# A change to a kernel

A Trainium2 kernel in raw Bass. Each change is traced through the code before it is run; then its result is given, and at the end why.

## The inputs

From the reference program:

~~~python
kernel_name = 'mk_sandwich_d1_jaxref_r8_2d8a92'
~~~

The reference program's inputs, by name, type and shape:

~~~text
L0_attn_x: float32 [2, 1024, 128]
L0_attn_w_in: float32 [384, 128]
L0_attn_kernel_offsets: float32 [16, 16]
L0_attn_kernel_amplitudes: float32 [16, 16]
L0_attn_kernel_sharpness: float32 [16, 16]
L0_ffn_ln1_w: float32 [128]
L0_ffn_ln1_b: float32 [128]
L0_ffn_w_qkv: float32 [128, 384]
L0_ffn_w_proj: float32 [128, 128]
L0_ffn_ln2_w: float32 [128]
L0_ffn_ln2_b: float32 [128]
L0_ffn_gate_w: float32 [128, 8]
L0_ffn_gate_b: float32 [8]
L0_ffn_w1: float32 [8, 128, 512]
L0_ffn_w2: float32 [8, 512, 128]
~~~

## The kernel

This version passes the check below. Parts that the changes do not touch are left out, as marked.

~~~python
import concourse.bass as bass
from concourse import mybir
from contextlib import ExitStack
import numpy as np
def sandwich_kernel(nc, x, w_in, offsets, amplitudes, sharpness, ln1_w, ln1_b, w_qkv, w_proj,
                    ln2_w, ln2_b, gate_w, gate_b, w1, w2, out):
    fp32, bf16 = mybir.dt.float32, mybir.dt.bfloat16
    ALU, ACT, AX = mybir.AluOpType, mybir.ActivationFunctionType, mybir.AxisListType
    B, L, D = x.shape
    P = 128
    T = B * L
    TT = T // P
    H = offsets.shape[0]
    NK = offsets.shape[1]
    DH = D // H
    SCALE = float(np.float32(1.0) / np.sqrt(np.float32(DH)))
    EPS = 1e-5
    E, _, HID = w1.shape
    HC = HID // P
    U = B * H
    QB = L // P
    N = 512
    G = T // N
    TG = N // P
    LEAST = -3.0e38
    PAIRS = H // 2
    KR = 7 * DH
    QK_DMAS = 8
# ... lines 29 to 34 stand in the diff
    LAST = NS - 4 * (BODIES - 1)
    tokens_dram = nc.dram_tensor("tokens", (T, D), fp32, kind="Internal").ap()
    moe_dram = nc.dram_tensor("moe_out", (T + NS * P, D), fp32, kind="Internal").ap()
    qp_dram = [nc.dram_tensor(f"q_parts{a}", (H, DH, 3, T), bf16, kind="Internal").ap() for a in range(2)]
# ... lines 39 to 44 stand in the diff
        def sem(name):
            return ctx.enter_context(nc.semaphore(name))
        x_res = sb("x_res", [P, TT, D])
        y_res = sb("y_res", [P, TT, D])
        norm = sb("norm", [P, TT, D])
        feat = sb("feat", [P, T])
        v_nat = sb("v_nat", [P, TT, D])
        q_rows = sb("q_rows", [P, 2, T], bf16)
# ... lines 53 to 68 stand in the diff
        at = [0]
        def inside(n):
            at[0] += n
# ... lines 72 to 87 left out
        w_moe = sb("w_moe", [P, E, 2 * HID])
# ... lines 89 to 92 left out
        ident = sb("ident", [P, P])
        ident_b = sb("ident_b", [P, P], bf16)
# ... lines 95 to 97 left out
        meanvar = sb("meanvar", [P, TT, 2])
        std = sb("std", [P, TT])
# ... lines 100 to 106 stand in the diff
        max_rows = sb("max_rows", [3 * QB, 2, P], bf16)
        gate = sb("gate", [P, TT, E])
        gate_max = sb("gate_max", [P, TT, 1])
        onehot = sb("onehot", [P, TT + 1, E], bf16)
        before = sb("before", [P, P], bf16)
# ... lines 112 to 138 left out
        bank = ctx.enter_context(nc.psum_tensor("bank", [P, 8, N], fp32))
        SA = [bank[:, 0:2, :], bank[:, 2:4, :]]
        SB = [bank[:, 4, :], bank[:, 5, :]]
        AV = [bank[:, 6, :], bank[:, 7, :]]
# ... lines 143 to 148 left out
        moe_loaded = sem("moe_loaded")
        consts_ready = sem("consts_ready")
        pool_step = sem("pool_step")
# ... lines 152 to 157 stand in the diff
        bias_exp = sem("bias_exp")
        bias_mm = sem("bias_mm")
        bias_out = sem("bias_out")
# ... lines 161 to 179 left out
        part_lo = [sem(f"part{a}_lo") for a in range(2)]
        v_evac = [sem(f"v{a}_evac") for a in range(2)]
# ... lines 182 to 193 stand in the diff
        av_done = [sem(f"av{a}_done") for a in range(2)]
        o_ready = [sem(f"o{a}_ready") for a in range(2)]
# ... lines 196 to 206 stand in the diff
        gate_mm = sem("gate_mm")
        gate_step = sem("gate_step")
# ... lines 209 to 227 left out
        out_ready = sem("out_ready")
# ... lines 229 to 240 stand in the diff
        def dve_tiles_before(n):
            return n * TT - act_tiles_before(n)
        def norm_group_out(eng, n, g):
            eng.wait_ge(ln_out_dve, dve_tiles_before(n) + (g + 1) * (TG - ACT_TILES[n]))
            eng.wait_ge(ln_out_act, act_tiles_before(n) + (g + 1) * ACT_TILES[n])
        WARM = 12
        MAX_AT = 2
        max_t = [bank[0:3 * QB, 6 + n, L // 4:L // 4 + P // 2].bitcast(bf16) for n in range(2)]
        AU = 2
# ... lines 250 to 252 left out
        def _(sp):
# ... lines 254 to 270 left out
            def store_parts(a, groups):
                for g in groups:
# ... lines 273 to 276 left out
                    sp.wait_ge(part_lo[a], 2 * g + 2)
                    for t in range(3):
                        sp.dma_start(kp_dram[a][:, t, :, cols], parts[:, 1, t, cols]).then_inc(parts_stored[a], 16)
                    if a == 0 and g == 0:
# ... lines 281 to 287 stand in the diff
                    ring = (q_ring, k_ring)[s][slot]
                    one = (qp_dram, kp_dram)[s][a][bass.ds(h, 1), 0, 0, lo:hi]
                    pairs = ([[0, 2], [T, 3 * DH]], [[T, 2 * DH], [0, 3]])[s]
                    last = (qp_dram[a][bass.ds(h, 1), :, 0, lo:hi], kp_dram[a][bass.ds(h, 1), 2, :, lo:hi])[s]
                    for f in range(2):
                        sp.dma_start(ring[f * HP:f * HP + 6 * DH, lo:hi],
                                     bass.AP(one.tensor, one.offset, pairs + [[1, hi - lo]])).then_inc(loaded, 16)
                        sp.dma_start(ring[f * HP + 6 * DH:f * HP + KR, lo:hi],
                                     last.rearrange("o d n -> (o d) n")).then_inc(loaded, 16)
            def first_rows(a):
                store_parts(a, range(G // 2))
# ... lines 299 to 355 stand in the diff
                sp.dma_start(token_tiles[:, g * TG:(g + 1) * TG, :], norm[:, g * TG:(g + 1) * TG, :]).then_inc(tokens_stored, 16)
            sp.wait_ge(y_scattered, 16 * NS)
# ... lines 358 to 366 left out
        def _(pool):
            steps = [0]
            def chain(ins):
                steps[0] += 1
                ins.then_inc(pool_step, 1)
                pool.wait_ge(pool_step, steps[0])
# ... lines 373 to 380 left out
            chain(nc.gpsimd.affine_select(out=amp_sel[:], in_=amp_sel[:], compare_op=ALU.is_ge, fill=0.0, base=0,
                                          pattern=[[P, 2], [-NK, VM]], channel_multiplier=1))
            nc.gpsimd.affine_select(out=amp_sel[:], in_=amp_sel[:], compare_op=ALU.is_ge, fill=0.0,
                                    base=NK - 1, pattern=[[-P, 2], [NK, VM]], channel_multiplier=-1).then_inc(mask_ready, 1)
            pool.wait_ge(ident_ready, 2)
# ... lines 386 to 394 stand in the diff
            chain(nc.gpsimd.memset(onehot[:], 0.0))
            chain(nc.gpsimd.memset(ones_b[:], 1.0))
            chain(nc.gpsimd.affine_select(out=before[:], in_=ones_b[:], compare_op=ALU.is_gt, fill=0.0, base=0,
                                          pattern=[[1, P]], channel_multiplier=-1))
# ... lines 399 to 406 left out
            pool.sem_inc(moe_consts_ready, 1)
            def v_of(a, h, slot, wait):
                if wait:
                    pool.wait_ge(av_done[a], B * (h - 1))
# ... lines 411 to 459 stand in the diff
                    pool.wait_ge(slot_t_mm, j - 3)
# ... lines 461 to 476 left out
        def _(act):
# ... lines 478 to 508 left out
            for t in range(2):
                act.wait_ge(bias_sq, t + 1)
                nc.scalar.activation(bias_e[:, t, :], bias_e[:, t, :], ACT.Exp,
                                     scale=neg_sharp[:, t:t + 1]).then_inc(bias_exp, 1)
            def evacuate(a, u, slot, wait):
                act.wait_ge(av_done[a], u + 1)
                if wait:
# ... lines 516 to 569 stand in the diff
                nc.scalar.activation(feat[:, g * N:(g + 1) * N], bank[:, g, :], ACT.Identity, scale=ln_par[:, 2:3],
                                     bias=ln_par[:, 3:4]).then_inc(feat_ready, 1)
# ... lines 572 to 585 left out
        def _(dve):
# ... lines 587 to 645 left out
            def scale_unit(a, u, h, b, slot):
                out_t = AV[slot][:, L // 4:L // 2].rearrange("p (s c m) -> p c s m", s=2, c=4)
                dve.wait_ge(unit_t_mm[a], u + 1)
                dve.sem_inc(past_wait_dve, 1)
                nc.vector.reciprocal(recip[:, slot], out_t[:, :, :, DH]).then_inc(unit_recip[a], 1)
                dve.wait_ge(unit_recip[a], u + 1)
                dve.sem_inc(past_wait_dve, 1)
# ... lines 653 to 690 stand in the diff
                dve.wait_ge(unit_scaled[0], U - 1 if g < G // 2 else U)
            norm_stats(1, norm, last_units)
            def add_x(g, ts):
                nc.vector.tensor_tensor(x_res[:, ts, :], x_res[:, ts, :], norm[:, ts, :], ALU.add).then_inc(x_added[0], 1)
# ... lines 695 to 697 left out
            norm_stats(3, y_res, lambda g: norm_group_out(dve, 2, g))
            norm_apply(3, y_res, norm)
# ... lines 700 to 734 stand in the diff
                    scale_unit(1, U - 1, H - 1, B - 1, B - 1)
# ... lines 736 to 745 left out
            def chain(ins):
                n[0] += 1
                ins.then_inc(gate_step, 1)
                dve.wait_ge(gate_step, n[0])
# ... lines 750 to 790 left out
            chain(nc.vector.tensor_tensor(ended[:], spread_ap(end_tile[:, :, :], [0, NS], [1, E]),
                                          spread_ap(tile_no[:, :], [1, NS], [0, E]), ALU.is_le))
            chain(nc.vector.tensor_reduce(expert_f[:], ended[:], AX.X, ALU.add))
# ... lines 794 to 800 stand in the diff
                if not first:
                    dve.wait_ge(down_mm, j - 3)
                    dve.sem_inc(past_wait_dve, 1)
# ... lines 804 to 847 left out
        def _(pe):
# ... lines 849 to 894 left out
            def to_natural(a, u, slot, wait, maxima=False):
                pe.wait_ge(o_ready[a], u + 1)
# ... lines 897 to 903 stand in the diff
                ins.then_inc(unit_t_mm[a], 1)
            def scores_a(slot, head_slot, b, qb, f):
                rows = slice(f * HP, f * HP + KR)
                return nc.tensor.matmul(SA[slot][:, f, :], q_ring[head_slot][rows, b * L + qb * P:b * L + (qb + 1) * P],
                                        k_ring[head_slot][rows, b * L + f * N:b * L + (f + 1) * N], start=True, stop=True)
            def weigh_v(a, ul, kb, last_inc):
                head_slot, b = (ul // B) % 2, ul % B
                W = L // 4
                for c in range(4):
                    ins = nc.tensor.matmul(AV[ul % 2][VM * c:VM * (c + 1), 0:W], v_ring[:, head_slot, b * QB + kb, :],
                                           prob[:, ul % 2, kb, c * W:(c + 1) * W], start=(kb == 0), stop=(kb == QB - 1),
                                           tile_position=(0, VM * c))
                if last_inc:
                    ins.then_inc(av_done[a], 1)
            def before_av(a, i, ul, guard_bank):
                u = 4 * i + ul
                if ul % 2 == 0:
                    pe.wait_ge(v_ready[a], 2 * i + ul // 2 + 1)
                if guard_bank:
# ... lines 923 to 972 stand in the diff
            keep_warm(WARM)
            transposes(1, norm, lambda g: norm_group_out(pe, 3, g))
            pe.wait_ge(weights_loaded, 16 * 8)
# ... lines 976 to 1039 stand in the diff
                        ins = nc.tensor.transpose(bank[:, g % 2, tt * P:(tt + 1) * P], norm[:, g * TG + tt, :], ident[:])
                    ins.then_inc(tp_done, 1)
# ... lines 1042 to 1137 left out
    shape = inputs['L0_attn_x'].shape
# ... lines 1139 to 1142 left out
~~~

## The check

Each version is built for the chip and then run in the instruction-level simulator with its race detector on. The run must end, and the outputs must be finite and agree with the reference within bounds. A version can fail by a data race, a semaphore race, a deadlock, NaN or inf, wrong values, a read of memory that it has not written, or a refusal by the build. The simulator fills memory that was never written with NaN and refuses most reads of bytes that still belong to an earlier tile.

## Change 1, to the kernel above

~~~diff
--- before.py
+++ after.py
@@ -29,6 +29,7 @@
     HP = P // 2
     UB = 8
     TAW = 2 * L - P
+    SKW = 2 * L - 32
     VM = 32
     NS = (T - E) // P + E
     BODIES = -(-NS // 4)
@@ -39,6 +40,7 @@
     kp_dram = [nc.dram_tensor(f"k_parts{a}", (H, 3, DH, T), bf16, kind="Internal").ap() for a in range(2)]
     maxima_dram = nc.dram_tensor("maxima_rows", (2, 3 * QB, P), bf16, kind="Internal").ap()
     bias_dram = nc.dram_tensor("bias_rows", (H, 2 * L), fp32, kind="Internal").ap()
+    bp_dram = nc.dram_tensor("bias_parts", (H, 3, 2 * L), bf16, kind="Internal").ap()
     with ExitStack() as ctx:
         def sb(name, shape, dt=fp32):
             return ctx.enter_context(nc.sbuf_tensor(name, shape, dt))
@@ -53,16 +55,18 @@
         k_rows = sb("k_rows", [P, 2, T], bf16)
         tables = sb("tables", [P, 4096])
         bias_tab = tables[:, 0:2 * TAW].rearrange("p (s c) -> p s c", s=2)
-        more_rows = tables[:, 0:2 * T].bitcast(bf16).rearrange("p (o s n) -> p o s n", o=2, s=2)
+        more_rows = sb("more_rows", [P, 2, 2, T], bf16)
+        skew = feat[:, :].bitcast(bf16).rearrange("p (s c) -> p s c", s=2)
+        no_use = [y_res[:, n * TG:(n + 1) * TG, :].rearrange("p t d -> p (t d)").bitcast(bf16) for n in range(2)]
         q_ring = [q_rows[:, 0], q_rows[:, 1], more_rows[:, 0, 0], more_rows[:, 0, 1]]
         k_ring = [k_rows[:, 0], k_rows[:, 1], more_rows[:, 1, 0], more_rows[:, 1, 1]]
-        NT = 4
-        logit = sb("logit", [P, NT, L])
         prob_mem = sb("prob_mem", [P, 2 * QB * L])
         prob = prob_mem[:, :].rearrange("p (s k q) -> p s k q", s=2, k=QB)
         bias_e = prob_mem[:, 0:4096].rearrange("p (t n) -> p t n", t=2)
         rel_pos = prob_mem[:, 4096:6144]
         bias_row = prob_mem[:, 6144:6144 + N]
+        bias_rest = prob_mem[:, 6144 + N:6144 + 2 * N]
+        bias_parts = prob_mem[:, 7168:7168 + 3 * N // 2].bitcast(bf16).rearrange("p (t n) -> p t n", t=3)
         parts = prob_mem[:, 8192:14336].bitcast(bf16).rearrange("p (s t n) -> p s t n", s=2, t=3)
         rest = prob_mem[:, 14336:16384].rearrange("p (r s n) -> p r s n", r=2, s=2)
         WE = 2 * HID
@@ -100,7 +104,7 @@
         rstd = sb("rstd", [P, TT])
         shift_by = sb("shift_by", [P, TT])
         recip = sb("recip", [P, 2, 4, 2])
-        row_max = sb("row_max", [P, QB])
+        flip = sb("flip", [96, 32], bf16)
         unit_max = sb("unit_max", [P, 2, QB])
         max_rest = sb("max_rest", [P, 2, QB])
         max_parts = sb("max_parts", [P, 2, 3 * QB], bf16)
@@ -152,6 +156,7 @@
         ident_ready = sem("ident_ready")
         mask_ready = sem("mask_ready")
         ones_ready = sem("ones_ready")
+        flip_ready = sem("flip_ready")
         sharp_ready = sem("sharp_ready")
         amp_ready = sem("amp_ready")
         bias_sq = sem("bias_sq")
@@ -182,12 +187,12 @@
         parts_stored = [sem(f"parts{a}_stored") for a in range(2)]
         first_loaded = [sem(f"first{a}_loaded") for a in range(2)]
         qk_loaded = [[sem(f"qk{a}_loaded{s}") for s in range(4)] for a in range(2)]
-        kb_minus = sem("kb_minus")
+        bias_split = sem("bias_split")
+        bias_parts_stored = sem("bias_parts_stored")
+        skew_loaded = [sem(f"skew_loaded{s}") for s in range(2)]
         tab_loaded = [sem(f"tab_loaded{s}") for s in range(2)]
         sa_done = [sem(f"sa{a}_done") for a in range(2)]
         max_done = [sem(f"max{a}_done") for a in range(2)]
-        shift_dve = sem("shift_dve")
-        shift_act = sem("shift_act")
         sb_done = [sem(f"sb{a}_done") for a in range(2)]
         exp_done = [sem(f"exp{a}_done") for a in range(2)]
         v_ready = [sem(f"v{a}_ready") for a in range(2)]
@@ -196,11 +201,11 @@
         unit_t_mm = [sem(f"unit{a}_t_mm") for a in range(2)]
         unit_recip = [sem(f"unit{a}_recip") for a in range(2)]
         unit_scaled = [sem(f"unit{a}_scaled") for a in range(2)]
-        split_step = sem("split_step")
-        max_t_mm = sem("max_t_mm")
-        max_copied = sem("max_copied")
-        mrow_stored = sem("mrow_stored")
-        mrow_loaded = [sem(f"mrow_loaded{s}") for s in range(2)]
+        split_step = [sem(f"split{a}_step") for a in range(2)]
+        max_t_mm = [sem(f"max{a}_t_mm") for a in range(2)]
+        max_copied = [sem(f"max{a}_copied") for a in range(2)]
+        mrow_stored = [sem(f"mrow{a}_stored") for a in range(2)]
+        mrow_loaded = [[sem(f"mrow{a}_loaded{s}") for s in range(2)] for a in range(2)]
         proj_mm = sem("proj_mm")
         proj_added = sem("proj_added")
         x_added = [sem(f"x_added_{e}") for e in ("dve", "pool")]
@@ -229,12 +234,6 @@
         out_stored = sem("out_stored")
         past_wait_dve = sem("past_wait_dve")
         past_wait_pool = sem("past_wait_pool")
-        SHIFT_BY = "ADADADAD"
-        shift_sem = {"D": shift_dve, "A": shift_act}
-        def shift_count(i, l):
-            who = SHIFT_BY[l % QB]
-            per_body = 4 * SHIFT_BY.count(who)
-            return i * per_body + sum(SHIFT_BY[m % QB] == who for m in range(l + 1))
         ACT_TILES = (1, 2, 2, 1, 1, 2)
         def act_tiles_before(n):
             return G * sum(ACT_TILES[:n])
@@ -281,7 +280,8 @@
                         store_bias()
                     if a == 0 and g == 1:
                         sp.wait_ge(bias_stored, 16 * 4)
-                        table_of(0, 0)
+                        for half in range(2):
+                            table_of(0, 0, half)
                 sp.wait_ge(parts_stored[a], 16 * 4 * (groups[-1] + 1))
             def rows_of(a, h, slot, loaded, which=(0, 1), lo=0, hi=T):
                 for s in which:
@@ -299,57 +299,70 @@
                 rows_of(a, 0, 0, first_loaded[a], lo=0, hi=L)
                 store_parts(a, range(G // 2, G))
                 rows_of(a, 0, 0, qk_loaded[a][0], lo=L, hi=T)
-            def table_of(h, slot):
-                row = bias_dram[bass.ds(h, 1), 0:TAW]
-                src = bass.AP(row.tensor, row.offset, [[1, P], [1, TAW]])
-                sp.dma_start(bias_tab[:, slot, :], src).then_inc(tab_loaded[slot], 16)
+            def table_of(h, slot, half):
+                row = bias_dram[bass.ds(h, 1), half * HP:half * HP + TAW]
+                src = bass.AP(row.tensor, row.offset, [[1, HP], [1, TAW]])
+                sp.dma_start(bias_tab[half * HP:(half + 1) * HP, slot, :], src).then_inc(tab_loaded[slot], 16)
+            def skew_of(h, slot):
+                row = bp_dram[bass.ds(h, 1), 0, 0:SKW]
+                src = bass.AP(row.tensor, row.offset, [[2 * L, 3], [1, 32], [1, SKW]])
+                sp.dma_start(skew[0:96, slot, 0:SKW], src).then_inc(skew_loaded[slot], 16)
+            def experts_of(e):
+                sp.dma_start(w_moe[:, e, 0:HID], w1[e]).then_inc(moe_loaded, 16)
+                sp.dma_start(w_moe[:, e, HID:2 * HID].rearrange("p (c d) -> p c d", c=HC),
+                             w2[e].rearrange("(c p) d -> p c d", p=P)).then_inc(moe_loaded, 16)
             sp.wait_ge(ones_ready, 1)
             first_rows(0)
             rows_of(0, 1, 1, qk_loaded[0][1])
-            table_of(1, 1)
-            sp.dma_start(w_moe[:, :, 0:HID], w1.rearrange("e d n -> d e n")).then_inc(moe_loaded, 16)
-            for e in range(E):
-                sp.dma_start(w_moe[:, e, HID:2 * HID].rearrange("p (c d) -> p c d", c=HC),
-                             w2[e].rearrange("(c p) d -> p c d", p=P)).then_inc(moe_loaded, 16)
-            def pair1(i):
-                for hl in range(2):
-                    h = 2 * i + hl
-                    sp.wait_ge(sa_done[0], QB * B * (h + 1))
-                    rows_of(0, h + 2, hl, qk_loaded[0][hl])
-                    sp.wait_ge(max_done[0], QB * B * (h + 1))
-                    table_of(h + 2, hl)
-            pair1(0)
-            with sp.Fori(1, PAIRS - 1) as i:
-                pair1(i)
-            first_rows(1)
-            rows_of(1, 1, 1, qk_loaded[1][1])
-            def maxima_of(u, ul):
-                sp.wait_ge(max_copied, u + 1)
+            for half in range(2):
+                table_of(1, 1, half)
+            sp.wait_ge(bias_split, 4)
+            for c in range(4):
+                sp.dma_start(bp_dram[:, :, c * N:(c + 1) * N], bias_parts[VM * c:VM * c + H]).then_inc(bias_parts_stored, 16)
+            sp.wait_ge(bias_parts_stored, 16 * 4)
+            sp.wait_ge(v_evac[0], G)
+            for h in range(2):
+                skew_of(h, h)
+            def maxima_of(a, u, ul):
+                sp.wait_ge(max_copied[a], u + 1)
                 head_slot, b = (ul // B) % 4, ul % B
-                sp.dma_start(maxima_dram[ul % 2], max_rows[:, ul % 2, :]).then_inc(mrow_stored, 16)
-                sp.wait_ge(mrow_stored, 16 * (u + 1))
+                sp.dma_start(maxima_dram[ul % 2], max_rows[:, ul % 2, :]).then_inc(mrow_stored[a], 16)
+                sp.wait_ge(mrow_stored[a], 16 * (u + 1))
                 maxima = maxima_dram[ul % 2].rearrange("(p q) c -> p (q c)", p=3)
                 for f in range(2):
                     sp.dma_start(q_ring[head_slot][f * HP + KR:f * HP + KR + 3, b * L + f * N:b * L + (f + 1) * N],
-                                 maxima[:, f * N:(f + 1) * N]).then_inc(mrow_loaded[ul % 2], 16)
-            sp.wait_ge(kb_minus, 2)
-            rows_of(1, 2, 2, qk_loaded[1][2])
-            maxima_of(0, 0)
-            rows_of(1, 3, 3, qk_loaded[1][3])
-            def body2(i, first=False, last=False):
-                for ul in range(UB):
-                    u = UB * i + ul
-                    if not (last and ul == UB - 1):
-                        maxima_of(u + 1, ul + 1)
-                    if not (first and ul < B) and not (last and ul >= B):
+                                 maxima[:, f * N:(f + 1) * N]).then_inc(mrow_loaded[a][ul % 2], 16)
+            def stage(a):
+                rows_of(a, 2, 2, qk_loaded[a][2])
+                maxima_of(a, 0, 0)
+                rows_of(a, 3, 3, qk_loaded[a][3])
+                def body(i, first=False, last=False):
+                    for ul in range(UB):
+                        u = UB * i + ul
                         hl = ul // B
-                        if ul % B == 0:
-                            sp.wait_ge(sb_done[1], 2 * QB * u)
-                        rows_of(1, 4 * i + hl + 3, (hl + 3) % 4, qk_loaded[1][(hl + 3) % 4], which=(ul % B,))
-            body2(0, first=True)
-            with sp.Fori(1, U // UB - 1) as i:
-                body2(i)
-            body2(U // UB - 1, last=True)
+                        if not (last and ul == UB - 1):
+                            maxima_of(a, u + 1, ul + 1)
+                        if not (first and ul < B):
+                            if ul % B == 0:
+                                sp.wait_ge(sb_done[a], 2 * QB * u)
+                            if not (last and ul >= B):
+                                rows_of(a, 4 * i + hl + 3, (hl + 3) % 4, qk_loaded[a][(hl + 3) % 4], which=(ul % B,))
+                            if a == 0 and ul % B == 0 and not (last and ul >= UB - B):
+                                skew_of(4 * i + hl + 1, (hl + 1) % 2)
+                        if a == 0 and not (last and ul >= UB - 2 * B):
+                            if ul % B == 0:
+                                sp.wait_ge(max_done[0], QB * (u + B))
+                            table_of(4 * i + hl + 2, hl % 2, ul % B)
+                        if a == 0 and first:
+                            experts_of(ul)
+                body(0, first=True)
+                with sp.Fori(1, U // UB - 1) as i:
+                    body(i)
+                body(U // UB - 1, last=True)
+            stage(0)
+            first_rows(1)
+            rows_of(1, 1, 1, qk_loaded[1][1])
+            stage(1)
             token_tiles = tokens_dram.rearrange("(t p) d -> p t d", p=P)
             for g in range(G):
                 norm_group_out(sp, 4, g)
@@ -386,9 +399,15 @@
             pool.wait_ge(mask_ready, 1)
             for rows in (32, 96):
                 chain(nc.gpsimd.memset(k_rows[rows:rows + 32], -1.0))
+                chain(nc.gpsimd.memset(more_rows[rows:rows + 32, 1], -1.0))
             chain(nc.gpsimd.memset(v_ring[:], 0.0))
             chain(nc.gpsimd.memset(v_ring[:, :, :, DH:DH + 1], 1.0))
             pool.sem_inc(ones_ready, 1)
+            chain(nc.gpsimd.memset(flip[:], 0.0))
+            for n in range(3):
+                chain(nc.gpsimd.affine_select(out=flip[:], in_=flip[:], compare_op=ALU.not_equal, fill=1.0,
+                                              base=-31 - 32 * n, pattern=[[1, 32]], channel_multiplier=1))
+            pool.sem_inc(flip_ready, 1)
             nc.gpsimd.iota(order[:], [[-1, E]], base=E, channel_multiplier=0,
                            allow_small_or_imprecise_dtypes=True).then_inc(consts_ready, 1)
             pool.wait_ge(consts_ready, 2)
@@ -411,49 +430,49 @@
                 pool.sem_inc(past_wait_pool, 1)
                 nc.gpsimd.tensor_copy(v_ring[:, slot, :, 0:DH],
                                       v_nat[:, :, bass.ds(h * DH, DH)]).then_inc(v_ready[a], 1)
-            pool.wait_ge(v_evac[0], G)
-            def pair1(i, first=False):
-                for hl in range(2):
-                    v_of(0, 2 * i + hl, hl, not first)
-            pair1(0, first=True)
-            with pool.Fori(1, PAIRS) as i:
-                pair1(i)
-            pool.wait_ge(max_done[0], QB * U)
-            pool.wait_ge(v_ready[0], H)
-            for rows in (32, 96):
-                nc.gpsimd.memset(more_rows[rows:rows + 32, 1], -1.0).then_inc(kb_minus, 1)
-            pool.wait_ge(kb_minus, 2)
+            pool.wait_ge(bias_out, 1)
+            nc.gpsimd.tensor_copy(bias_parts[:, 0, :], bias_row).then_inc(bias_split, 1)
+            pool.wait_ge(bias_split, 1)
+            nc.gpsimd.tensor_tensor(bias_rest, bias_row, bias_parts[:, 0, :], ALU.subtract).then_inc(bias_split, 1)
+            pool.wait_ge(bias_split, 2)
+            nc.gpsimd.tensor_copy(bias_parts[:, 1, :], bias_rest).then_inc(bias_split, 1)
+            pool.wait_ge(bias_split, 3)
+            nc.gpsimd.tensor_tensor(bias_parts[:, 2, :], bias_rest, bias_parts[:, 1, :], ALU.subtract).then_inc(bias_split, 1)
+            def split_maxima(a, u, slot):
+                pool.wait_ge(max_done[a], QB * (u + 1))
+                m, r = unit_max[:, slot, :], max_rest[:, slot]
+                hi, mid, lo = (max_parts[:, slot, n * QB:(n + 1) * QB] for n in range(3))
+                pool.sem_inc(past_wait_pool, 1)
+                nc.gpsimd.tensor_copy(hi, m).then_inc(split_step[a], 1)
+                pool.wait_ge(split_step[a], 4 * u + 1)
+                nc.gpsimd.tensor_tensor(mid, m, hi, ALU.subtract).then_inc(split_step[a], 1)
+                nc.gpsimd.tensor_tensor(r, m, hi, ALU.subtract).then_inc(split_step[a], 1)
+                pool.wait_ge(split_step[a], 4 * u + 3)
+                nc.gpsimd.tensor_tensor(lo, r, mid, ALU.subtract).then_inc(split_step[a], 1)
+            def stage(a):
+                pool.wait_ge(v_evac[a], G)
+                if a:
+                    pool.wait_ge(av_done[0], U)
+                split_maxima(a, 0, 0)
+                split_maxima(a, 1, 1)
+                def body(i, first=False, last=False):
+                    for ul in range(UB):
+                        if ul % 2 == 0:
+                            v_of(a, 4 * i + ul // 2, (ul // 2) % 2, not (first and ul < 4))
+                        if not (last and ul >= UB - AU):
+                            split_maxima(a, UB * i + ul + AU, ul % 2)
+                body(0, first=True)
+                with pool.Fori(1, U // UB - 1) as i:
+                    body(i)
+                body(U // UB - 1, last=True)
+            stage(0)
             def add_odd_groups(dst, wait, added):
                 for g in range(1, G, 2):
                     ts = slice(g * TG, (g + 1) * TG)
                     wait(g)
                     nc.gpsimd.tensor_tensor(dst[:, ts, :], dst[:, ts, :], norm[:, ts, :], ALU.add).then_inc(added, 1)
             add_odd_groups(x_res, lambda g: norm_group_out(pool, 1, g), x_added[1])
-            def split_maxima(u, slot):
-                pool.wait_ge(max_done[1], QB * (u + 1))
-                m, r = unit_max[:, slot, :], max_rest[:, slot]
-                hi, mid, lo = (max_parts[:, slot, n * QB:(n + 1) * QB] for n in range(3))
-                pool.sem_inc(past_wait_pool, 1)
-                nc.gpsimd.tensor_copy(hi, m).then_inc(split_step, 1)
-                pool.wait_ge(split_step, 4 * u + 1)
-                nc.gpsimd.tensor_tensor(mid, m, hi, ALU.subtract).then_inc(split_step, 1)
-                nc.gpsimd.tensor_tensor(r, m, hi, ALU.subtract).then_inc(split_step, 1)
-                pool.wait_ge(split_step, 4 * u + 3)
-                nc.gpsimd.tensor_tensor(lo, r, mid, ALU.subtract).then_inc(split_step, 1)
-            pool.wait_ge(v_evac[1], G)
-            pool.wait_ge(av_done[0], U)
-            split_maxima(0, 0)
-            split_maxima(1, 1)
-            def body2(i, first=False, last=False):
-                for ul in range(UB):
-                    if ul % 2 == 0:
-                        v_of(1, 4 * i + ul // 2, (ul // 2) % 2, not (first and ul < 4))
-                    if not (last and ul >= UB - AU):
-                        split_maxima(UB * i + ul + AU, ul % 2)
-            body2(0, first=True)
-            with pool.Fori(1, U // UB - 1) as i:
-                body2(i)
-            body2(U // UB - 1, last=True)
+            stage(1)
             pool.wait_ge(tokens_stored, 16 * G)
             def gather(j):
                 if j >= 4:
@@ -516,54 +535,29 @@
                     act.wait_ge(unit_t_mm[a], u - 1)
                 nc.scalar.copy(o_ring[:, slot, :], AV[slot][:, 0:L // 4]).then_inc(o_ready[a], 1)
             projections(0)
-            def shift(i, l):
-                if SHIFT_BY[l % QB] == "A":
-                    act.wait_ge(max_done[0], 4 * QB * i + l + 1)
-                    t = logit[:, l % NT, :]
-                    nc.scalar.activation(t, t, ACT.Identity, scale=-1.0,
-                                         bias=row_max[:, l % QB:l % QB + 1]).then_inc(shift_act, 1)
-            def pair1(i, first=False, last=False):
-                for l in range(4 * QB):
-                    ul, qb = l // QB, l % QB
-                    if qb == 1 and not (first and ul < 2):
-                        evacuate(0, 4 * i + ul - 2, ul % 2, not (first and ul < 4))
-                    if qb == 0 and not (first and ul < 2):
-                        act.wait_ge(av_done[0], 4 * i + ul - 1)
-                    for j in range(2):
-                        act.wait_ge(sb_done[0], 8 * QB * i + 2 * l + j + 1)
-                        nc.scalar.activation(prob[:, ul % 2, 4 * j:4 * j + 4, qb * P:(qb + 1) * P],
-                                             SB[j].rearrange("p (k q) -> p k q", k=4), ACT.Exp,
-                                             scale=-1.0 if SHIFT_BY[qb] == "A" else 1.0).then_inc(exp_done[0], 1)
-                    if not (last and l + 2 >= 4 * QB):
-                        shift(i, l + 2)
-            for l in range(2):
-                shift(0, l)
-            pair1(0, first=True)
-            with act.Fori(1, PAIRS - 1) as i:
-                pair1(i)
-            pair1(PAIRS - 1, last=True)
-            for u in (U - 2, U - 1):
-                evacuate(0, u, u % 2, True)
+            def stage(a):
+                def body(i, first=False):
+                    for ul in range(UB):
+                        u = UB * i + ul
+                        if not (first and ul < 2):
+                            act.wait_ge(av_done[a], u - 1)
+                        for kb in range(QB):
+                            if kb == 2 and not (first and ul < 1):
+                                evacuate(a, u - 1, (ul - 1) % 2, not (first and ul < 3))
+                            for half in range(2):
+                                act.wait_ge(sb_done[a], 2 * (QB * u + kb) + half + 1)
+                                nc.scalar.activation(prob[:, ul % 2, kb, half * N:(half + 1) * N], SB[half],
+                                                     ACT.Exp).then_inc(exp_done[a], 1)
+                body(0, first=True)
+                with act.Fori(1, U // UB) as i:
+                    body(i)
+                evacuate(a, U - 1, (U - 1) % 2, True)
+            stage(0)
             norm_part(1, norm, norm)
             norm_part(2, x_res, y_res)
             norm_part(3, y_res, norm)
             projections(1)
-            def body2(i, first=False):
-                for ul in range(UB):
-                    u = UB * i + ul
-                    if not (first and ul < 2):
-                        act.wait_ge(av_done[1], u - 1)
-                    for kb in range(QB):
-                        if kb == 2 and not (first and ul < 1):
-                            evacuate(1, u - 1, (ul - 1) % 2, not (first and ul < 3))
-                        for half in range(2):
-                            act.wait_ge(sb_done[1], 2 * (QB * u + kb) + half + 1)
-                            nc.scalar.activation(prob[:, ul % 2, kb, half * N:(half + 1) * N], SB[half],
-                                                 ACT.Exp).then_inc(exp_done[1], 1)
-            body2(0, first=True)
-            with act.Fori(1, U // UB) as i:
-                body2(i)
-            evacuate(1, U - 1, (U - 1) % 2, True)
+            stage(1)
             norm_part(4, y_res, norm)
             for g in range(G // 2):
                 act.wait_ge(tp_done, 3 * G + g + 1)
@@ -653,38 +647,49 @@
                 nc.vector.tensor_tensor(norm[:, b * QB:(b + 1) * QB, bass.ds(h * DH, DH)].rearrange("p (c s) j -> p c s j", s=2),
                                         out_t[:, :, :, 0:DH], spread_ap(recip[:, slot], [2, 4], [1, 2], [0, DH]),
                                         ALU.mult).then_inc(unit_scaled[a], 1)
-            def shift(i, l):
-                if SHIFT_BY[l % QB] == "D":
-                    dve.wait_ge(max_done[0], 4 * QB * i + l + 1)
-                    t = logit[:, l % NT, :]
-                    nc.vector.tensor_scalar(t, t, row_max[:, l % QB:l % QB + 1], None, ALU.subtract).then_inc(shift_dve, 1)
-            def pair1(i, first=False):
-                for l in range(4 * QB):
-                    s, qb = 4 * QB * i + l, l % QB
-                    head_slot = l // (2 * QB)
-                    if l % (2 * QB) == 0:
-                        dve.wait_ge(tab_loaded[head_slot], 16 * (i + 1))
-                    dve.wait_ge(sa_done[0], s + 1)
-                    if not (first and l < NT):
-                        dve.wait_ge(sb_done[0], 2 * (s - NT) + 2)
+            def block_max(a, u, qb, slot, head_slot):
+                dve.wait_ge(sa_done[a], QB * u + qb + 1)
+                scores = SA[qb % 2].rearrange("p a n -> p (a n)")
+                if a == 0:
                     dve.sem_inc(past_wait_dve, 1)
                     tab = bias_tab[:, head_slot, qb * P + L - 1:qb * P + L]
                     bias = bass.AP(tab.tensor, tab.offset, [list(tab.ap[0]), [-1, L]])
-                    nc.vector.tensor_tensor_reduce(
-                        out=logit[:, l % NT, :], in0=SA[l % 2].rearrange("p a n -> p (a n)"), in1=bias,
-                        scale=1.0, scalar=LEAST, op0=ALU.add, op1=ALU.max,
-                        accum_out=row_max[:, qb:qb + 1]).then_inc(max_done[0], 1)
-                    if l:
-                        shift(i, l - 1)
-                    if l == 4 * QB - 1:
-                        shift(i, l)
-                    if qb == 5 and not (first and l < 2 * QB):
-                        ul = l // QB
-                        scale_unit(0, 4 * i + ul - 2, 2 * i + ul // 2 - 1, ul % 2, ul % 2)
-            pair1(0, first=True)
-            with dve.Fori(1, PAIRS) as i:
-                pair1(i)
-            scale_unit(0, U - 2, H - 1, 0, 0)
+                    nc.vector.tensor_tensor_reduce(out=no_use[qb % 2], in0=scores, in1=bias, scale=1.0, scalar=LEAST, op0=ALU.add,
+                                                   op1=ALU.max, accum_out=unit_max[:, slot, qb:qb + 1]).then_inc(max_done[0], 1)
+                else:
+                    nc.vector.tensor_reduce(unit_max[:, slot, qb:qb + 1], scores, AX.X, ALU.max).then_inc(max_done[1], 1)
+            def maxima_out(a, u, slot, stored):
+                dve.wait_ge(max_t_mm[a], u + 1)
+                if stored:
+                    dve.wait_ge(mrow_stored[a], 16 * (u - 1))
+                nc.vector.tensor_copy(max_rows[:, slot, :], max_t[slot]).then_inc(max_copied[a], 1)
+            def stage(a):
+                if a == 0:
+                    dve.wait_ge(tab_loaded[0], 32)
+                for qb in range(QB):
+                    block_max(a, 0, qb, 0, 0)
+                for qb in range(QB):
+                    block_max(a, 1, qb, 1, 0)
+                    if qb == MAX_AT:
+                        maxima_out(a, 0, 0, False)
+                def body(i, first=False, last=False):
+                    for ul in range(UB):
+                        u, hl = UB * i + ul, (ul + AU) // B
+                        done = last and ul >= UB - AU
+                        if a == 0 and ul % B == 0 and not done:
+                            dve.wait_ge(tab_loaded[hl % 2], 32 * (2 * i + hl // 2 + 1))
+                        for qb in range(QB):
+                            if not done:
+                                block_max(a, u + AU, qb, ul % 2, hl % 2)
+                            if qb == MAX_AT and not (last and ul == UB - 1):
+                                maxima_out(a, u + 1, (ul + 1) % 2, not (first and ul == 0))
+                        if not (first and ul == 0):
+                            scale_unit(a, u - 1, 4 * i + (ul + 1) // 2 - 1, (ul - 1) % 2, (ul - 1) % 2)
+                body(0, first=True)
+                with dve.Fori(1, U // UB - 1) as i:
+                    body(i)
+                body(U // UB - 1, last=True)
+            stage(0)
             def last_units(g):
                 if g == G // 2:
                     scale_unit(0, U - 1, H - 1, 1, 1)
@@ -700,35 +705,7 @@
             dve.wait_ge(weights_loaded, 16 * 8)
             feature_major(1, 0)
             projections(1)
-            def block_max(u, qb, slot):
-                dve.wait_ge(sa_done[1], QB * u + qb + 1)
-                nc.vector.tensor_reduce(unit_max[:, slot, qb:qb + 1], SA[qb % 2].rearrange("p a n -> p (a n)"),
-                                        AX.X, ALU.max).then_inc(max_done[1], 1)
-            def maxima_out(u, slot, stored):
-                dve.wait_ge(max_t_mm, u + 1)
-                if stored:
-                    dve.wait_ge(mrow_stored, 16 * (u - 1))
-                nc.vector.tensor_copy(max_rows[:, slot, :], max_t[slot]).then_inc(max_copied, 1)
-            for qb in range(QB):
-                block_max(0, qb, 0)
-            for qb in range(QB):
-                block_max(1, qb, 1)
-                if qb == MAX_AT:
-                    maxima_out(0, 0, False)
-            def body2(i, first=False, last=False):
-                for ul in range(UB):
-                    u = UB * i + ul
-                    for qb in range(QB):
-                        if not (last and ul >= UB - AU):
-                            block_max(u + AU, qb, ul % 2)
-                        if qb == MAX_AT and not (last and ul == UB - 1):
-                            maxima_out(u + 1, (ul + 1) % 2, not (first and ul == 0))
-                    if not (first and ul == 0):
-                        scale_unit(1, u - 1, 4 * i + (ul + 1) // 2 - 1, (ul - 1) % 2, (ul - 1) % 2)
-            body2(0, first=True)
-            with dve.Fori(1, U // UB - 1) as i:
-                body2(i)
-            body2(U // UB - 1, last=True)
+            stage(1)
             feature_major(2, None, range(G // 2), 2)
             def add_projection(g):
                 if g == G // 2:
@@ -794,7 +771,7 @@
             chain(nc.vector.tensor_scalar(expert_f[:], expert_f[:], float(E - 1), None, ALU.min))
             nc.vector.tensor_copy(expert_u[:], expert_f[:]).then_inc(expert_known, 1)
             dve.wait_ge(expert_known, 1)
-            dve.wait_ge(moe_loaded, 16 * (1 + E))
+            dve.wait_ge(moe_loaded, 16 * 2 * E)
             def weights(i, n, first):
                 j = 4 * i + n
                 e = dve.value_load(expert_u[0:1, bass.ds(j, 1)], min_val=0, max_val=E - 1)
@@ -897,7 +874,7 @@
                 if wait:
                     pe.wait_ge(unit_scaled[a], u - 1)
                 if maxima:
-                    pe.wait_ge(max_copied, u + 3)
+                    pe.wait_ge(max_copied[a], u + 3)
                 for half in range(2):
                     ins = nc.tensor.transpose(AV[slot][:, L // 4 + half * P:L // 4 + (half + 1) * P],
                                               o_ring[:, slot, half * P:(half + 1) * P], ident[:])
@@ -923,50 +900,86 @@
                     pe.wait_ge(unit_scaled[a], u - 1)
             pe.wait_ge(part_rest[0], 2 * G)
             pe.wait_ge(v_evac[0], G)
-            def block_a(i, l, first):
-                s = 4 * QB * i + l
-                ul, qb = l // QB, l % QB
-                if first and l == 0:
-                    pe.wait_ge(first_loaded[0], 16 * QK_DMAS)
-                elif l % (2 * QB) == (QB if first and l < 2 * QB else 0):
-                    pe.wait_ge(qk_loaded[0][(ul // B) % 2], 16 * QK_DMAS * (i + 1 + l // (4 * QB)))
-                if not (first and l < 2):
-                    pe.wait_ge(max_done[0], s - 1)
-                for f in range(2):
-                    ins = scores_a(l % 2, (ul // B) % 2, ul % B, qb, f)
-                ins.then_inc(sa_done[0], 1)
-            def pair1(i, first=False, last=False):
-                for l in range(4 * QB):
-                    ul, qb = l // QB, l % QB
-                    pe.wait_ge(shift_sem[SHIFT_BY[qb]], shift_count(i, l))
-                    for j in range(2):
-                        if not (first and l == 0):
-                            pe.wait_ge(exp_done[0], 8 * QB * i + 2 * l + j - 1)
-                        for k in range(4):
-                            ins = nc.tensor.transpose(SB[j][:, k * P:(k + 1) * P],
-                                                      logit[:, l % NT, (4 * j + k) * P:(4 * j + k + 1) * P], ident[:])
-                        ins.then_inc(sb_done[0], 1)
-                    if not (last and l + 3 >= 4 * QB):
-                        block_a(i, l + 3, first)
-                    if not (first and ul == 0):
-                        if qb == 0:
-                            before_av(0, i, ul - 1, not (first and ul < 3))
-                            pe.wait_ge(exp_done[0], 2 * QB * (4 * i + ul))
-                        weigh_v(0, (ul - 1) % 4, qb, qb == QB - 1)
-                    if qb == 2 and not (first and ul < 2):
-                        to_natural(0, 4 * i + ul - 2, ul % 2, not (first and ul < 4))
-            for l in range(3):
-                block_a(0, l, True)
-            pair1(0, first=True)
-            with pe.Fori(1, PAIRS - 1) as i:
-                pair1(i)
-            pair1(PAIRS - 1, last=True)
-            before_av(0, PAIRS - 1, 3, True)
+            def block_a(a, u, ul, qb, guard, halves=(0, 1)):
+                if guard:
+                    pe.wait_ge(max_done[a], QB * u + qb - 1)
+                for f in halves:
+                    ins = scores_a(qb % 2, (ul // B) % 4, ul % B, qb, f)
+                return ins
+            def maxima_t(a, u, slot, guard):
+                pe.wait_ge(split_step[a], 4 * u + 4)
+                if guard:
+                    pe.wait_ge(o_ready[a], u - 1)
+                nc.tensor.transpose(max_t[slot], max_parts[:, slot, :], ident_b[:]).then_inc(max_t_mm[a], 1)
+            def scores_b(a, u, ul, kb, f, guard):
+                rows = slice(f * HP, f * HP + KR + 3)
+                b = ul % B
+                if guard:
+                    pe.wait_ge(exp_done[a], 2 * (QB * u + kb) + f - 1)
+                return nc.tensor.matmul(SB[f], k_ring[ul // B][rows, b * L + kb * P:b * L + (kb + 1) * P],
+                                        q_ring[ul // B][rows, b * L + f * N:b * L + (f + 1) * N],
+                                        start=True, stop=(a == 1))
+            def bias_b(ul, kb, f):
+                for c in range(4):
+                    at = f * N - kb * P - 32 * c + L - 32
+                    ins = nc.tensor.matmul(SB[f][32 * c:32 * (c + 1), :], flip[:], skew[0:96, (ul // B) % 2, at:at + N],
+                                           start=False, stop=True, tile_position=(0, 32 * c))
+                ins.then_inc(sb_done[0], 1)
+            def stage(a):
+                for qb in range(QB):
+                    if qb == 0:
+                        pe.wait_ge(first_loaded[a], 16 * QK_DMAS)
+                    block_a(a, 0, 0, qb, qb >= 2).then_inc(sa_done[a], 1)
+                pe.wait_ge(qk_loaded[a][0], 16 * QK_DMAS)
+                for qb in range(QB):
+                    block_a(a, 1, 1, qb, True).then_inc(sa_done[a], 1)
+                    if qb == MAX_AT:
+                        maxima_t(a, 0, 0, False)
+                if a == 0:
+                    pe.wait_ge(flip_ready, 1)
+                def body(i, first=False, last=False):
+                    for ul in range(UB):
+                        u, lu = UB * i + ul, ul + AU
+                        done = last and lu >= UB
+                        pe.wait_ge(mrow_loaded[a][ul % 2], 32 * (4 * i + ul // 2 + 1))
+                        if a == 0 and ul % B == 0:
+                            pe.wait_ge(skew_loaded[(ul // B) % 2], 16 * (2 * i + ul // (2 * B) + 1))
+                        for kb in range(QB):
+                            guard = not (first and ul == 0 and kb == 0)
+                            if kb == 0 and lu % B == 0 and not done:
+                                pe.wait_ge(qk_loaded[a][(lu // B) % 4], 16 * QK_DMAS * (i + 1 + lu // UB))
+                            for f in range(2):
+                                ins = scores_b(a, u, ul, kb, f, guard)
+                                if a == 1:
+                                    ins.then_inc(sb_done[1], 1)
+                                if not done:
+                                    ins = block_a(a, u + AU, lu, kb, f == 0, (1 - f,))
+                            if not done:
+                                ins.then_inc(sa_done[a], 1)
+                            if kb == MAX_AT and not (last and ul == UB - 1):
+                                maxima_t(a, u + 1, (ul + 1) % 2, not (first and ul == 0))
+                            if a == 0:
+                                for f in range(2):
+                                    bias_b(ul, kb, f)
+                            if kb < 2:
+                                if not (first and ul == 0):
+                                    pe.wait_ge(exp_done[a], 2 * (QB * (u - 1) + kb + 6) + 2)
+                                    weigh_v(a, (ul - 1) % UB, kb + 6, kb == 1)
+                            else:
+                                if kb == 2:
+                                    before_av(a, UB // 4 * i, ul, not (first and ul < 2))
+                                pe.wait_ge(exp_done[a], 2 * (QB * u + kb - 2) + 2)
+                                weigh_v(a, ul, kb - 2, False)
+                            if kb == 6 and not (first and ul == 0):
+                                to_natural(a, u - 1, (ul - 1) % 2, not (first and ul < 3), not (last and ul == UB - 1))
+                body(0, first=True)
+                with pe.Fori(1, U // UB - 1) as i:
+                    body(i)
+                body(U // UB - 1, last=True)
+            stage(0)
             pe.wait_ge(exp_done[0], 2 * QB * U)
-            for kb in range(QB):
-                weigh_v(0, 3, kb, kb == QB - 1)
-                if kb == 1:
-                    to_natural(0, U - 2, 0, True)
+            for kb in (6, 7):
+                weigh_v(0, 3, kb, kb == 7)
             to_natural(0, U - 1, 1, True)
             pe.wait_ge(unit_scaled[0], U)
             norm_group_out(pe, 2, G - 1)
@@ -976,64 +989,7 @@
             projections(1, w_qkv_sb[:, 0, :], w_qkv_sb[:, 1, :], w_qkv_sb[:, 2, :])
             pe.wait_ge(part_rest[1], 2 * G)
             pe.wait_ge(v_evac[1], G)
-            def block_a2(u, ul, qb, guard, halves=(0, 1)):
-                if guard:
-                    pe.wait_ge(max_done[1], QB * u + qb - 1)
-                for f in halves:
-                    ins = scores_a(qb % 2, (ul // B) % 4, ul % B, qb, f)
-                return ins
-            def maxima_t(u, slot, guard):
-                pe.wait_ge(split_step, 4 * u + 4)
-                if guard:
-                    pe.wait_ge(o_ready[1], u - 1)
-                nc.tensor.transpose(max_t[slot], max_parts[:, slot, :], ident_b[:]).then_inc(max_t_mm, 1)
-            for qb in range(QB):
-                if qb == 0:
-                    pe.wait_ge(first_loaded[1], 16 * QK_DMAS)
-                block_a2(0, 0, qb, qb >= 2).then_inc(sa_done[1], 1)
-            pe.wait_ge(qk_loaded[1][0], 16 * QK_DMAS)
-            for qb in range(QB):
-                block_a2(1, 1, qb, True).then_inc(sa_done[1], 1)
-                if qb == MAX_AT:
-                    maxima_t(0, 0, False)
-            def scores_b(u, ul, kb, f, guard):
-                rows = slice(f * HP, f * HP + KR + 3)
-                b = ul % B
-                if guard:
-                    pe.wait_ge(exp_done[1], 2 * (QB * u + kb) + f - 1)
-                nc.tensor.matmul(SB[f], k_ring[ul // B][rows, b * L + kb * P:b * L + (kb + 1) * P],
-                                 q_ring[ul // B][rows, b * L + f * N:b * L + (f + 1) * N],
-                                 start=True, stop=True).then_inc(sb_done[1], 1)
-            def body2(i, first=False, last=False):
-                for ul in range(UB):
-                    u, lu = UB * i + ul, ul + AU
-                    done = last and lu >= UB
-                    pe.wait_ge(mrow_loaded[ul % 2], 32 * (4 * i + ul // 2 + 1))
-                    for kb in range(QB):
-                        guard = not (first and ul == 0 and kb == 0)
-                        if kb == 0 and lu % B == 0 and not done:
-                            pe.wait_ge(qk_loaded[1][(lu // B) % 4], 16 * QK_DMAS * (i + 1 + lu // UB))
-                        scores_b(u, ul, kb, 0, guard)
-                        scores_b(u, ul, kb, 1, guard)
-                        if not done:
-                            block_a2(u + AU, lu, kb, True).then_inc(sa_done[1], 1)
-                        if kb == MAX_AT and not (last and ul == UB - 1):
-                            maxima_t(u + 1, (ul + 1) % 2, not (first and ul == 0))
-                        if kb < 2:
-                            if not (first and ul == 0):
-                                pe.wait_ge(exp_done[1], 2 * (QB * (u - 1) + kb + 6) + 2)
-                                weigh_v(1, (ul - 1) % UB, kb + 6, kb == 1)
-                        else:
-                            if kb == 2:
-                                before_av(1, UB // 4 * i, ul, not (first and ul < 2))
-                            pe.wait_ge(exp_done[1], 2 * (QB * u + kb - 2) + 2)
-                            weigh_v(1, ul, kb - 2, False)
-                        if kb == 6 and not (first and ul == 0):
-                            to_natural(1, u - 1, (ul - 1) % 2, not (first and ul < 3), not (last and ul == UB - 1))
-            body2(0, first=True)
-            with pe.Fori(1, U // UB - 1) as i:
-                body2(i)
-            body2(U // UB - 1, last=True)
+            stage(1)
             def output_transposes(groups):
                 for g in groups:
                     for tt in range(TG):
~~~

### Trace

1. Hunks in order.
 - SKW, bp_dram, the skew view of `feat`, no_use views of `y_res`; more_rows becomes its own tensor; `logit` and `row_max` go; bias_rest, bias_parts (in prob_mem) and flip appear.
 - Semaphores: flip_ready, bias_split, bias_parts_stored, skew_loaded added; kb_minus and shift_* removed; the maxima semaphores become one set per attention.
 - SP: half tables, skew loads, experts per unit, a shared `stage(a)`.
 - Pool: early -1 rows, flip, the bias split, shared splitting of maxima.
 - ACT, DVE, PE: `stage(a)` replaces pair1/body2; attention 0 gains `bias_b`. moe_loaded is waited at 16*2*E.

2. Sizes. `QB == 8` (kb runs to 7) gives L = 1024; T = 2048, B = 2, TT = 16, G = 4, D = 128. KR + 3 must fit in 64 rows, so DH = 8, H = 16, KR = 56, U = 32, four bodies of eight units. logit was 4*1024*4 = 16 KiB; more_rows is 4*2048*2 = 16 KiB; flip costs 64 B and row_max gave back 32 B. Growth is trivial. bias_rest is 6656:7168 and bias_parts 7168:7936, below parts at 8192. no_use: 4*128 fp32 make 1024 bf16, matching L.

3. Does the bias formula agree? skew[32n+p, x] = part n of bias[p+x]. flip is filled where p + j - 31 - 32n = 0, so column j picks row 32n+31-j. The product is bias[31-j+at+q] with `at = f * N - kb * P - 32 * c + L - 32`, that is bias[L-1+q-k] in global q and k. The DVE table gives bias[p + qb*P + L-1-k], the same. Lowest `at`: 0-896-96+992 = 0. Highest: 512+992 = 1504, end 2016 = SKW. The DMA's last element in a row is 31+2015 = 2046 < 2048. The table halves end at 64+63+1919 = 2046. Indices hold.

4. Is the accumulation legal? `scores_b` starts SB[f] with start=True over 128 partitions; the four `bias_b` matmuls add with start=False on quadrants c. Between them come SA matmuls and the maxima transpose into bank 6 or 7, which cannot clear bits of bank 4 or 5; the Trainium skill's PSUM page limits a first matmul's clearing to its own bank. The increment sits on c = 3, and the TensorE page says matmuls complete in program order. K = 96 with column tile 32c starts at row 0 as `weigh_v` does; the Trainium skill does not say that 96 contraction rows are refused.

5. Is skew overwriting a live `feat`? SP passes first_rows(0), which waits for part_lo through all groups, then `sp.wait_ge(v_evac[0], G)`; Q, K and V products have been read out. Later `skew_of(4 * i + hl + 1, ...)` follows `sb_done[a] >= 2*QB*u`. At u = 2 that is 32, all of head 0, whose slot head 2 takes. Counts: head 4i+hl waits 16*(2i+hl//2+1); head 2 waits 32, head 15 waits 128. The last body loads 13, 14, 15. The next fp32 writes of feat are after stage 0. Closed.

6. Is bias_parts destroyed before it is stored? ACT writes prob slot 0, kb 7, over 7168:8192. That exp follows sb_done, PE's skew wait, SP's `bias_parts_stored` 64, and `bias_split` 4. Pool waits 1, 2, 3 between dependent steps. bias_row is read after bias_out; its writer stands in left-out lines.

7. Tables. At head h SP waits max_done >= 8*(2h+2): both units of h are reduced before slot h%2 is replaced by h+2. DVE waits 32*(2i+hl//2+1), two halves per load; for hl = 4 in body 0 that is 32*3 on slot 0, the third load (heads 0, 2, 4). The last loads are 14 and 15 at i = 3, hl 0 and 1. Exact.

8. Rings. At u = 2h SP loads head h+3 over the slot of h-1, whose scores are covered by sb_done 16u; `block_a` of that head ran even earlier. Heads 4..6 come in body 0, 7..10 in body 1, and 15 at the last body's hl = 0. Waits 128*(i+1+lu//8) match eight DMAs each. The -1 rows of both k rings precede ones_ready, which SP awaits; row loads stop at 56, leaving 56..58 at -1. q rows 56..58 come from mrow DMAs, waited at 32 per unit per slot. Stage 1 reuses slots only after part_lo[1], past PE's stage 0.

9. Does splitting block_a race with DVE? `block_a(a, u + AU, lu, kb, f == 0, (1 - f,))`: the first half issued carries the guard max_done >= 8(u+2)+kb-1, freeing SA[kb%2]; the second follows on the same queue and takes the increment. no_use[qb%2] is rewritten two blocks later, and sa_done for that block already depends on max_done of the older one. Ordered. The reduce output is bf16, but unit_max stays fp32 and nobody reads no_use until y_res is written anew after stage 0. Whether earlier left-out lines use y_res does not show.

10. unit_max slot u%2 is rewritten for u+2 after maxima_out(u), which waits max_t_mm, which waits split_step 4u+4, so Pool is finished. max_rows waits mrow_stored 16(u-1). The maxima transpose goes to bank 6+(u+1)%2 while weigh_v from kb 2 writes bank 6+u%2; PE returns to the former in to_natural at kb 6 after max_copied >= u+2. o_ready >= u keeps ACT's evacuation ahead of the transpose.

11. Is there a cycle, now that bias_b stands after maxima_t? At kb = 2 PE waits o_ready u; ACT evacuates u-1 after exp (u, 1), whose sb_done was issued at kb 1, and av_done u was issued at kb 1. DVE after block (u+2, 2) waits for that transpose; PE needed only block 0's maximum by then. SP issues maxima_of(u+1) before it waits sb_done 16u. max_done 8(u+2) is met before PE finishes unit u. Pool's v_of waits av_done u-2. None closes a loop.

12. End of stage 0. PE waits exp_done 512, weighs kb 6 and 7 of ul 3 (prob slot 1, v slot 1: unit 31), and transposes. ACT evacuates U-1; DVE scales 30 in the last body and 31 in last_units. Counts agree.

13. Experts: body 0 calls experts_of(0..7), two DMAs each; the wait 16*2*E matches if E is 8; a smaller E would fail at w1[e].

14. Weighing: no fault stands. The riskiest new access is skew over feat, closed by the v_evac and sb_done waits; the residue is unseen use of y_res and the 96-row operand. The forecast is that the version passes.

Verdict before the run: it passes the check (chance of passing: 80 in 100).

### Result

The version passed the check. It also gave the right result on a Trainium2 chip.

## Why change 1 passed

A near version failed with a data race:

~~~text
RaceCondition: Single-core race (core 0)
WRITE(y_res) without proper synchronization with prior op WRITE(y_res) which is DVE instruction #72, but this WRITE is only synchronized with DVE instructions through #69.
Prior Instruction I-4465 : DVE TENSOR_TENSOR_REDUCE_ADD_MAX out=[dt.bfloat16@y_res_set:[[4096, 128], [1, 1024]], dt.float32@unit_max_set:[[16, 128], [1, 1]]] in=[dt.float32@bank_set:[[4096, 128], [1, 1024]], dt.float32@tables_set+1023:[[4096, 128], [-1, 1024]], -300000000000000000000000000000000000000, 1] isa_opcode=174 verify=True op_name=TENSOR_TENSOR_REDUCE_ADD_MAX rd1_en=True subdim=0 shape=CustomDveShape.TTSS imm2=0.0 row=1 perf_max=0 stateful=False 
[cut]
~~~

From that version to this one:

~~~diff
--- before.py
+++ after.py
@@ -58,5 +58,5 @@
         more_rows = sb("more_rows", [P, 2, 2, T], bf16)
         skew = feat[:, :].bitcast(bf16).rearrange("p (s c) -> p s c", s=2)
-        no_use = y_res[:, 0:TG, :].rearrange("p t d -> p (t d)").bitcast(bf16)
+        no_use = [y_res[:, n * TG:(n + 1) * TG, :].rearrange("p t d -> p (t d)").bitcast(bf16) for n in range(2)]
         q_ring = [q_rows[:, 0], q_rows[:, 1], more_rows[:, 0, 0], more_rows[:, 0, 1]]
         k_ring = [k_rows[:, 0], k_rows[:, 1], more_rows[:, 1, 0], more_rows[:, 1, 1]]
@@ -655,5 +655,5 @@
                     tab = bias_tab[:, head_slot, qb * P + L - 1:qb * P + L]
                     bias = bass.AP(tab.tensor, tab.offset, [list(tab.ap[0]), [-1, L]])
-                    nc.vector.tensor_tensor_reduce(out=no_use, in0=scores, in1=bias, scale=1.0, scalar=LEAST, op0=ALU.add,
+                    nc.vector.tensor_tensor_reduce(out=no_use[qb % 2], in0=scores, in1=bias, scale=1.0, scalar=LEAST, op0=ALU.add,
                                                    op1=ALU.max, accum_out=unit_max[:, slot, qb:qb + 1]).then_inc(max_done[0], 1)
                 else:
~~~

The easiest place to break was the discarded elementwise output of `tensor_tensor_reduce`: every block maximum of attention 0 writes it, and DVE has no wait on its own previous block. The near version gave every block one `no_use`. Its message names a write of `y_res` by DVE #72, while the later write is ordered only through #69. The printed operands of I-4465 (`tables_set+1023`, `unit_max_set` without offset) fit unit 0, qb 0; the first unit of a later even head would print the same ones. The second instruction is cut; it is likely the qb 1 block, whose scores PE issues unguarded because the guard is `qb >= 2`.

Here `no_use[qb % 2]` puts neighbours in different halves. A half returns two blocks later, and PE issues that block's scores only after `pe.wait_ge(max_done[a], QB * u + qb - 1)`. For unit 0, qb 2 this is 1, so block 0 is complete; for unit 1, qb 0 it is 7, so block 6 of unit 0 is complete. DVE's wait on `sa_done` carries that order over. The deciding rule, that two unordered DVE writes of the same bytes count as a race, comes from the message; the skill's DVE page measures only same-engine read-after-write. The version also gave the right result on a chip. No chip run of the near version is shown.

The trace in hindsight. The forecast was right. Step 9 decided it: `no_use[qb%2]` "is rewritten two blocks later", and the scores of that block wait for `max_done` of the older one; the near version's message confirms that this was the place to check. Step 14 nevertheless ranked skew over `feat` as the riskiest access, while the near run failed at `no_use`. Step 9 rested on unseen earlier uses of `y_res`, and step 4 on 96 contraction rows being accepted; the pass settles both for this kernel. The DH = 8 of step 2 is an inference from the row limit, consistent with D = 128 and with the counts.

To carry over. When a fused reduction gains a throw-away output, check each pair of writes to that scratch on the same engine: unless a wait or an explicit drain is added between them, the reuse distance must be at least the distance at which some existing semaphore chain already proves the older write complete.
